# A change to a kernel

A Trainium2 kernel in raw Bass. Each change is traced through the code before it is run; then its result is given, and at the end why.

## The inputs

The reference program's inputs, by name, type and shape:

~~~text
x: float32 [4, 512, 512]
ctx_512: float32 [4, 1601, 128]
L0_attn_wq: float32 [512, 512]
L0_attn_wk: float32 [512, 256]
L0_attn_wv: float32 [512, 256]
L0_attn_wo: float32 [512, 512]
L0_xattn_Wq: float32 [512, 512]
L0_xattn_Wkv_expand: float32 [1024, 128]
L0_xattn_Wout: float32 [512, 512]
L0_ffn_weight1: bfloat16 [1408, 512]
L0_ffn_weight2: bfloat16 [1408, 512]
L0_ffn_weight3: bfloat16 [512, 1408]
~~~

## The kernel

This version passes the check below. Parts that the changes do not touch are left out, as marked.

~~~python
from contextlib import ExitStack
import concourse.bass as bass
from concourse import mybir
F32, F32R, BF16, I32 = mybir.dt.float32, mybir.dt.float32r, mybir.dt.bfloat16, mybir.dt.int32
ALU = mybir.AluOpType
ACT = mybir.ActivationFunctionType
AX = mybir.AxisListType
P = 128
B, S, D = 4, 512, 512
NH, HD = 16, 32
NP = NH // 2
KT = D // P
TT = S // P
L = 128
FF = 1408
FT = FF // P
SCALE = float(HD) ** -0.5
# ... lines 18 to 25 left out
class Chain:
    def __init__(self, eng, sem, base=0):
        self.eng, self.sem, self.base, self.n = eng, sem, base, 0
# ... lines 29 to 32 left out
    def need(self, n=None):
        self.eng.wait_ge(self.sem, self.base + (self.n if n is None else n))
def nf4_stage(nc, w_nat, wq_dram, w_self, xt_dram, wh, wl, xin, xh, xl):
    W, NB, E = 3, FF * D // 64, FF * D // P
# ... lines 37 to 40 left out
    GW = W * E // NG
    GB, GK = GW // 512, GW // 64
    NT = len(NF4_UPTO)
    RING = 5
    HT = GW // P // 2
    MAGIC = 12582912.0
    assert NT % RING == 0 and NG % 2 == 1 and W * E % NG == 0
    flat = nc.dram_tensor("nf4_scalers", (W, NB), BF16).ap()
    flatq = nc.dram_tensor("nf4_scalers_q", (W, NB), BF16).ap()
    ctx = ExitStack()
    with ctx:
        def sb(name, shape, dt):
            return ctx.enter_context(nc.sbuf_tensor(f"nf4_{name}", shape, dt))
        def sem(name):
            return ctx.enter_context(nc.semaphore(f"nf4_{name}"))
        nat = sb("nat", [P, W * E], BF16)
        scal = sb("scal", [P, W * C], BF16)
        rec = sb("rec", [P, W * C], F32)
        dqn = sb("dqn", [P, W * C], BF16)
        tot = sb("tot", [P, W], F32)
        onesq = sb("ones", [P, P], F32)
        ident = sb("ident", [P, P], BF16)
        mean = sb("mean", [P, W], BF16)
        meanf = sb("meanf", [P, W], F32)
        sc = sb("sc", [SB, W, SPB, 64], BF16)
        cen = sb("cen", [SB, W, SPB, 64], BF16)
        amax = sb("amax", [SB, W, SPB], BF16)
        ramax = sb("ramax", [SB, W, SPB], F32)
        qf = sb("qf", [SB, W, SPB], BF16)
        rqf = sb("rqf", [SB, W, SPB], F32)
        qs = sb("qs", [SB, W, SPB, 64], BF16)
        qr = sb("qr", [SB, W, SPB, 64], F32)
        dq = sb("dq", [SB, W, SPB, 64], BF16)
# ... lines 74 to 77 left out
        ws = sb("w_self", [P, KT, wh.shape[2]], F32)
        acc = ctx.enter_context(nc.psum_tensor("nf4_acc", [P, 2, GB * 512], F32))
        tp = ctx.enter_context(nc.psum_tensor("nf4_tp", [P, 2, 512], F32))
        nat_in = [sem(f"nat_in{w}") for w in range(W)]
# ... lines 82 to 85 left out
        ws_in, hi_ok, lo_ok = sem("w_self_in"), sem("w_hi_ok"), sem("w_lo_ok")
# ... lines 87 to 104 left out
        def blocks(t, g):
            at = g * GK
            v = t[:, at:at + GK] if isinstance(g, int) else t[:, bass.ds(at, GK)]
            return v[:, :, None].broadcast_to([P, GK, 64])
        @block.sync
        def _(sp):
            for w in range(W):
                sp.dma_start(nat[:, E * w:E * w + E], w_nat[w]).then_inc(nat_in[w], 16)
            for w in range(W):
                sp.wait_ge(scal_ok, w + 1)
                sp.dma_start(flat_rows(flat, w), by_row(scal, w)).then_inc(flat_out, 16)
            sp.wait_ge(flat_out, 16 * W)
# ... lines 117 to 119 left out
            sp.wait_ge(dq_ok, W)
            sp.dma_start(flatq.rearrange("w (p s k) -> p w s k", p=SB, s=SPB), dq[:, :, :, :]).then_inc(flatq_out, 16)
            sp.wait_ge(flatq_out, 16)
            for w in range(W):
# ... lines 124 to 126 left out
            def stage(g, parity, before):
                sp.wait_ge(tp_free, g * 2 + 4)
                at = g * GW
                sp.dma_start(wq_dram[:, at:at + GW] if isinstance(g, int) else wq_dram[:, bass.ds(at, GW)],
# ... lines 131 to 136 left out
        def _(pool):
# ... lines 138 to 143 left out
            def divide(g, parity):
                at = g * GW
                v = nat[:, at:at + GW] if isinstance(g, int) else nat[:, bass.ds(at, GW)]
# ... lines 147 to 151 left out
            for kt in range(KT):
                pool.wait_ge(hi_ok, kt + 1)
                pool.tensor_tensor(wl[:, kt, :], ws[:, kt, :], wh[:, kt, :].bitcast(F32), ALU.subtract).then_inc(lo_ok, 1)
            pool.wait_ge(lo_ok, KT)
# ... lines 156 to 166 left out
        def _(pe):
            pe.wait_ge(const_ok, 2)
            pe.wait_ge(tot_ok, 1)
            nc.tensor.matmul(tp[:, 0, 0:W], onesq[:, :], tot[:, :], start=True, stop=True).then_inc(sum_ok, 1)
            pe.sem_inc(step_used, RING)
            pe.sem_inc(tp_full, 4)
            def transposes(g, parity):
                pe.wait_ge(round_ok, g + 3)
                for h in range(2):
                    pe.wait_ge(tp_free, g * 2 + (h + 1))
                    for j in range(HT):
                        at = P * (HT * h + j)
                        last = nc.tensor.transpose(tp[:, h, :].bitcast(BF16)[:, P * j:P * j + P],
                                                   wr[:, parity, at:at + P], ident[:, :])
                    last.then_inc(tp_full, 1)
            def stage(g, parity, before, first=False):
                for k in range(NT):
# ... lines 184 to 186 left out
                    for b in range(GB):
                        at = slice(512 * b, 512 * b + 512)
                        last = nc.tensor.matmul(acc[:, parity, at], ident[:, :], steps[:, k % RING, at],
                                                start=k == 0, stop=k == NT - 1)
                    last.then_inc(step_used, 1)
# ... lines 192 to 197 left out
        def _(act):
# ... lines 199 to 206 left out
            for kt in range(KT):
# ... lines 208 to 213 left out
        def _(dve):
            V = nc.vector
            ch = Chain(dve, seq)
            for w in range(W):
                dve.wait_ge(nat_in[w], 16)
                V.tensor_reduce(scal[:, cols(w)], nat[:, E * w:E * w + E].rearrange("p (c k) -> p c k", k=64),
                                AX.X, ALU.max, apply_absolute_value=True).then_inc(scal_ok, 1)
            dve.wait_ge(scal_ok, W)
            V.reduce_sum(tot[:, :], scal[:, :].rearrange("p (w c) -> p w c", w=W), AX.X).then_inc(tot_ok, 1)
            V.reciprocal(rec[:, :], scal[:, :]).then_inc(rec_ok, 1)
            def round_trip(g, parity):
                dve.wait_ge(dqn_in, 16 * W)
# ... lines 226 to 241 left out
            ch.tick(V.tensor_scalar(mean[:, :], tp[:, 0, 0:W], 1.0 / NB, None, ALU.mult))
# ... lines 243 to 246 left out
            for w in range(W):
                ch.tick(V.tensor_scalar(cen[:, w], sc[:, w], meanf[0:SB, w:w + 1], None, ALU.subtract))
            ch.need()
            ch.tick(V.tensor_reduce(amax[:, :, :], cen[:, :, :, :], AX.X, ALU.max, apply_absolute_value=True))
# ... lines 251 to 256 left out
            for w in range(W):
# ... lines 258 to 263 left out
            for w in range(W):
                ch.tick(V.tensor_tensor(dq[:, w], qr[:, w], rqf[:, w, :, None].broadcast_to([SB, SPB, 64]), ALU.mult))
            ch.need()
            for w in range(W):
# ... lines 268 to 272 left out
def attention_stage(nc, tag, cross, weights, x_dram, xt_dram, ctx_dram, rope_dram, out_dram):
    NQ = KT
    NK = 4 if cross else 2
    DV = 512 if cross else 256
    WW = 1024 if cross else 1536
    NS = 5 if cross else 4
    LEAD = 2
    SLOTS = 4
    KS = 2 if cross else 1
    STK = 16 * (6 + 3 * KS)
    PW = 1536 if cross else 2048
    VU = DV * TT // 1024
# ... lines 285 to 289 left out
        wv_at, wo_at = (lambda kt: (kt, 768)), (lambda g: (g, 1024))
    KC = 1 if cross else KT
    NEXT = {2: ["x0", "x1"], 3: ["q0"], 4: ["k0"], 5: ["k1"], 6: ["q1"]} if cross else \
        {2: ["q0"], 3: ["k0"], 4: ["q1"]}
    RAW = [what for p in sorted(NEXT) for what in NEXT[p]]
    VALUES = [f"v{u}" for u in range(VU)]
# ... lines 296 to 308 stand in the diff
            return m * ST_PER + (ST_PRO + (ST_BATCH if more else ST_LAST).index(what) + 1)
        if isinstance(m, int) and m == 0:
# ... lines 311 to 323 stand in the diff
    with ctx:
        def sb(name, shape, dt):
            return ctx.enter_context(nc.sbuf_tensor(f"{tag}_{name}", shape, dt))
        def sem(name):
            return ctx.enter_context(nc.semaphore(f"{tag}_{name}"))
        if cross:
            wh = sb("w_hi", [P, NS, WW], F32R)
            wl = sb("w_lo", [P, NS, WW], F32R)
            xh = sb("x_hi", [P, KT, S], F32R)
            xl = sb("x_lo", [P, KT, S], F32R)
# ... lines 334 to 345 left out
            rtab = sb("rope_tab", [P, 2, S], F32)
        qh = sb("q_hi", [P, NQ, S], F32R)
        ql = sb("q_lo", [P, NQ, S], F32R)
        kh = sb("k_hi", [P, NK, S], F32R)
        kl = sb("k_lo", [P, NK, S], F32R)
        vv = sb("v", [P, TT, DV], F32)
# ... lines 352 to 358 stand in the diff
        pvr = sb("pv_raw", [P, 2, S], F32)
        sumT = sb("sum_T", [P, S], F32)
        rcp = sb("rcp", [P, 16], F32)
        rcpT = sb("rcp_T", [P, S], F32)
        oh = sb("o_hi", [P, NQ, S], F32R)
        ol = sb("o_lo", [P, NQ, S], F32R)
# ... lines 365 to 370 left out
        ones = sb("ones", [P, HD], F32)
        sco = ctx.enter_context(nc.psum_tensor(f"{tag}_scores", [P, 2, 512], F32))
        stt = ctx.enter_context(nc.psum_tensor(f"{tag}_scores_T", [P, 2, 1024], F32))
        pv = ctx.enter_context(nc.psum_tensor(f"{tag}_pv", [P, 2, 512], F32))
        w_in = [sem(f"w_in{s}") for s in range(KT + 2)] if cross else []
        w_hi_ok, w_lo_ok = sem("w_hi_ok"), sem("w_lo_ok")
# ... lines 377 to 379 left out
        c_in, c_split = sem("c_in"), sem("c_split")
        cut = sem("cut")
        swapped, turned, summed = sem("swapped"), sem("raw_cos"), sem("rope_sum")
        hi_ok, o_hi = sem("raw_hi_ok"), sem("o_hi_ok")
        stk = [sem(f"stack_in{s}") for s in range(SLOTS)]
        mro = [sem(f"mrow_in{s}") for s in range(SLOTS)]
# ... lines 386 to 392 stand in the diff
        CONSTS = 5 if cross else 3
        block = ctx.enter_context(nc.Block())
        def loop(eng, body):
            with eng.Fori(0, B - 1) as n:
                body(n, True)
            body(B - 1, False)
# ... lines 399 to 407 stand in the diff
            for i in range(PARTS):
                if i == PARTS - 1:
                    sp.wait_ge(w_in[i - 1], 16)
                sp.dma_start(part_buffer(i), weight_part(weights.rearrange("s p c -> p s c"), i)).then_inc(w_in[i], 16)
            if not cross:
                sp.dma_start(rtab[:, :, :], rope_dram).then_inc(tab_in, 16)
            def load_stacks(m, p, free=None):
                s = p % SLOTS
                tiles = ("q0" if p < 4 else "q1", "k1" if cross and p >= 4 else "k0")
                count = cut_count(m, max(tiles, key=RAW.index))
                if free is not None:
                    sp.wait_ge(st_full, free)
                    sp.sem_inc(slots_free, 1)
                for lo in range(2):
                    if lo:
                        sp.wait_ge(cut, count)
                    elif cross:
                        sp.wait_ge(st_free, st_count(m, max(tiles, key=RAW.index)))
                    else:
                        sp.wait_ge(hi_ok, count)
                    for r in range(2):
                        at = 64 * (p % 2) + HD * r
                        for row, src in ((64, ql),) if lo else ((0, qh), (32, qh)):
                            sp.dma_start(qst[row:row + HD, s, r, :].bitcast(F32),
                                         src[at:at + HD, p // 2, :].bitcast(F32)).then_inc(stk[s], 16)
                    for r in range(KS):
                        at, g = (64 * (p % 2) + HD * r, p // 2) if cross else (HD * (p % 4), p // 4)
                        for row, src in ((32, kl),) if lo else ((0, kh), (64, kh)):
                            sp.dma_start(kst[row:row + HD, s, r, :].bitcast(F32),
                                         src[at:at + HD, g, :].bitcast(F32)).then_inc(stk[s], 16)
            def step(m, p, more):
                if p + SLOTS < NP or more:
                    load_stacks(*((m, p + SLOTS) if p + SLOTS < NP else (m + 1, p + SLOTS - NP)),
                                st_count(m, ("exp", p, 1, 1), more))
# ... lines 442 to 446 left out
            for p in range(SLOTS):
                load_stacks(0, p)
            for p in EARLY:
                step(0, p, True)
            sp.sem_inc(y_out, 32)
            def body(n, more):
                for p in LATE:
                    step(n, p, more)
                if more:
                    for p in EARLY:
                        step(n + 1, p, True)
                store(n)
            loop(sp, body)
            sp.wait_ge(y_out, 32 * B + 32)
        @block.gpsimd
        def _(pool):
# ... lines 463 to 467 left out
            def load_context(m, free=None):
                if free is not None:
# ... lines 470 to 506 left out
            def rotate(m, what):
# ... lines 508 to 511 left out
                pool.wait_ge(st_free, st_count(m, what))
# ... lines 513 to 520 left out
            def lo_of_o(m, g):
                pool.wait_ge(o_hi, m * NQ + (g + 1))
# ... lines 523 to 532 left out
                pool.dma_start(y[:, :, :], x_dram[n].rearrange("(t p) d -> p t d", p=P)).then_inc(res_in, 16)
            def body(n, more):
                if more and cross:
                    load_x(n + 1)
                    load_context(n + 1, (c_split, n + 1))
                if more and not cross:
                    load_turned(n + 1)
# ... lines 540 to 545 stand in the diff
                        lo_of_o(n, p // 2 - 1)
                    if more and not cross:
                        for what in NEXT.get(p, []):
                            rotate(n + 1, what)
                lo_of_o(n, NQ - 1)
            loop(pool, body)
        @block.tensor
        def _(pe):
            T = nc.tensor
            def body(n, more, first=False):
                sc_base = 0 if first else SC_PRO
                st_base = 0 if first else ST_PRO
                nsc, nst = [0], [0]
                def sc_bank():
                    i = nsc[0]
                    nsc[0] += 1
                    if not first or i >= 2:
                        pe.wait_ge(sc_free, n * SC_PER + (sc_base + i - 1))
                    return sco[:, (sc_base + i) % 2, :]
                def st_bank():
                    i = nst[0]
                    nst[0] += 1
                    if not first or i >= 2:
                        pe.wait_ge(st_free, n * ST_PER + (st_base + i - 1))
                    return stt[:, (st_base + i) % 2, :]
                def products(out, a_hi, a_lo, b_hi, b_lo, start, stop):
                    T.matmul(out, a_hi, b_hi, start=start, stop=False)
                    T.matmul(out, a_hi, b_lo, start=False, stop=False)
                    return T.matmul(out, a_lo, b_hi, start=False, stop=stop)
                def maxima(m, p, units):
                    s = p % SLOTS
                    if 0 in units:
                        pe.wait_ge(stk[s], m * (2 * STK) + STK * (p // SLOTS + 1))
                    for u in units:
                        r, t = u // TT, u % TT
                        width = max(256, P * (t + 1)) if cross else S
                        bank = sc_bank()
                        last = T.matmul(bank[:, 0:width], qst[0:96, s, r, P * t:P * t + P],
                                        kst[0:96, s, r if cross else 0, 0:width], start=True, stop=not cross)
                        if cross:
                            last = T.matmul(bank[:, P * t:P * t + P], ident16[:, :], cmask[:, :], start=False, stop=True)
                        last.then_inc(sc_full, 1)
                def turn_maxima(m, p):
                    bank = sc_bank()
# ... lines 590 to 596 stand in the diff
                    for i in range(2):
                        t = 2 * h + i
                        q0, at = ((0, 0), (128, 512), (256, 0), (256, 256))[t] if cross else (0, 512 * i)
                        last = T.matmul(bank[:, at:at + S - q0], kst[0:98, s, r if cross else 0, P * t:P * t + P],
                                        qst[0:98, s, r, q0:S], start=True, stop=not cross)
                        if cross:
                            at += P if t == 3 else 0
                            last = T.matmul(bank[:, at:at + P], cmask[:, :], ident16[:, :], start=False, stop=True)
# ... lines 605 to 624 stand in the diff
                    for i in range(2):
                        for kt in range(KT):
                            c = 512 * i + P * kt
                            last = T.transpose(bank[:, c:c + P], xin[:, 2 * h + i, P * kt:P * kt + P], ident[:, :])
                    last.then_inc(st_full, 1)
                def project(m, what):
                    g0, of_context = 2 * int(what[1]), cross and what[0] == "k"
                    bank = st_bank()
                    if of_context:
                        pe.wait_ge(c_split, m + 1)
                    elif cross:
# ... lines 636 to 638 left out
                    kc = KC if what[0] == "k" else KT
                    for i in range(2):
                        for kt in range(kc):
                            s, c = (wk_at if what[0] == "k" else wq_at)(kt, g0 + i)
                            a_hi, a_lo = (chi[:, :], clo[:, :]) if of_context else (xh[:, kt, :], xl[:, kt, :])
                            last = products(bank[:, 512 * i:512 * i + 512], wh[:, s, c:c + P], wl[:, s, c:c + P],
                                            a_hi, a_lo, kt == 0, kt == kc - 1)
                    last.then_inc(st_full, 1)
                def project_values(m):
                    if cross:
                        pe.wait_ge(c_split, m + 1)
                    for u in range(VU):
                        bank = st_bank()
                        for i in range(TT // VU):
                            t = (TT // VU) * u + i
                            for kt in range(KC):
# ... lines 655 to 657 left out
                                last = products(bank[:, DV * i:DV * i + DV], a_hi, a_lo, wh[:, s, c:c + DV],
                                                wl[:, s, c:c + DV], kt == 0, kt == KC - 1)
                        last.then_inc(st_full, 1)
                def project_out(m):
                    for t0 in range(0, TT, 2):
                        banks = [sc_bank(), sc_bank()]
                        for gs in (range(NQ - 1), (NQ - 1,)):
                            pe.wait_ge(o_ok, m * NQ + gs[-1] + 1)
                            for i in range(2):
                                c = P * (t0 + i)
                                for g in gs:
                                    s, w0 = wo_at(g)
                                    last = products(banks[i], oh[:, g, c:c + P], ol[:, g, c:c + P], wh[:, s, w0:w0 + D],
                                                    wl[:, s, w0:w0 + D], g == 0, g == NQ - 1)
                                if gs[-1] == NQ - 1:
                                    last.then_inc(sc_full, 1)
                def make(m, what):
                    if what[0] == "x":
                        turn_x(m, int(what[1]))
                    else:
                        project(m, what)
                def step(m, p, ahead):
                    back = (m, p - 1) if p > 0 else None if first else (m - 1, NP - 1)
                    if first and p == 0:
# ... lines 682 to 701 stand in the diff
                if first:
                    pe.wait_ge(const_ok, 1)
                    for what in RAW:
                        if cross and what == "q0":
                            pe.wait_ge(w_hi_ok, PARTS - 1)
                            pe.wait_ge(w_lo_ok, PARTS - 1)
                        make(0, what)
                    pe.wait_ge(const_ok, CONSTS)
                    if cross:
                        pe.wait_ge(w_lo_ok, PARTS)
                    maxima(0, 0, range(8))
                    turn_maxima(0, 0)
                    maxima(0, 1, range(8))
                    for p in EARLY:
                        step(0, p, False if p + LEAD >= NP else True)
                    assert (nsc[0], nst[0]) == (SC_PRO, ST_PRO), (nsc, nst)
                    return
                for p in LATE:
                    step(n, p, more)
                if more:
                    for p in EARLY:
# ... lines 723 to 729 stand in the diff
            loop(pe, body)
        @block.scalar
        def _(act):
            def hi_of_weights(i):
                act.wait_ge(w_in[i], 16)
                nc.scalar.activation(weight_part(wh, i), part_buffer(i), ACT.Copy).then_inc(w_hi_ok, 1)
            for i in range(PARTS - 1):
                hi_of_weights(i)
            def body(n, more, first=False):
                nst = [0]
                def full():
                    i = nst[0]
                    nst[0] += 1
                    act.wait_ge(st_full, n * ST_PER + ((0 if first else ST_PRO) + i + 1))
                    return stt[:, ((0 if first else ST_PRO) + i) % 2, :]
                def evacuate(m, what):
                    bank = full()
                    if what[0] == "x":
                        for i in range(2):
                            t = 2 * int(what[1]) + i
                            nc.scalar.activation(xh[:, :, P * t:P * t + P],
                                                 bank[:, 512 * i:512 * i + 512].rearrange("p (k c) -> p k c", c=P), ACT.Copy)
                    if cross and what[0] != "x":
                        hi, g0 = qh if what[0] == "q" else kh, 2 * int(what[1])
                        if not first:
                            for s in range(SLOTS):
                                act.wait_ge(stk[s], (m - 1) * (2 * STK) + STK * (g0 // 2 + 1))
                        nc.scalar.activation(hi[:, g0:g0 + 2, :], bank.rearrange("p (a c) -> p a c", a=2), ACT.Copy)
# ... lines 758 to 763 left out
                    nc.scalar.activation(raw[:, :], bank, ACT.Copy).then_inc(st_free, 1)
                def values(m):
                    for u in range(VU):
                        bank = full()
                        if u == 0 and not first:
                            act.wait_ge(pv_done, m * NP)
                        k = TT // VU
                        nc.scalar.activation(vv[:, k * u:k * u + k, :].rearrange("p a c -> p (a c)"), bank,
                                             ACT.Copy).then_inc(st_free, 1)
                def load_maxima(m, p):
                    act.wait_ge(sc_free, rows_count(m, p))
                    for part in range(2):
                        act.dma_start(qst[96 + part:97 + part, p % SLOTS].rearrange("o r (t c) -> o (r t) c", c=P).bitcast(F32),
                                      mrow[8 * part:8 * part + 8, p % 2, :].bitcast(F32)).then_inc(mro[p % SLOTS], 16)
# ... lines 778 to 808 stand in the diff
                            evacuate(m + 1, what)
                if first:
                    if not cross:
                        act.sem_inc(x_hi, 2)
                    for what in RAW:
                        evacuate(0, what)
                        if what == "x1":
                            hi_of_weights(PARTS - 1)
                    load_maxima(0, 0)
                    if cross:
                        act.wait_ge(w_lo_ok, PARTS)
                    nc.scalar.activation(pvr[:, 0, 0:HD], ones[:, :], ACT.Copy).then_inc(pv_free, 1)
                    for p in EARLY:
                        step(0, p, True)
                    return
                for p in LATE:
                    step(n, p, more)
                if more:
                    for p in EARLY:
                        step(n + 1, p, True)
                else:
                    copy_weighed(n, NQ - 1)
# ... lines 831 to 833 left out
        def _(dve):
            V = nc.vector
            def body(n, more, first=False, base=0):
                ch = Chain(dve, seq, base)
                nsc = [0]
                def full():
                    i = nsc[0]
                    nsc[0] += 1
                    dve.wait_ge(sc_full, n * SC_PER + ((0 if first else SC_PRO) + i + 1))
                    return sco[:, ((0 if first else SC_PRO) + i) % 2, :]
                def lo_of_weights(i):
                    dve.wait_ge(w_hi_ok, i + 1)
                    V.tensor_tensor(weight_part(wl, i), part_buffer(i), weight_part(wh, i).bitcast(F32),
                                    ALU.subtract).then_inc(w_lo_ok, 1)
# ... lines 848 to 852 left out
                def cut_raw(m, what):
                    dve.wait_ge(st_free, st_count(m, what))
# ... lines 855 to 865 left out
                def swap_waits(m, what):
                    dve.wait_ge(st_free, st_count(m, what))
# ... lines 868 to 872 left out
                def rotate_first(what):
# ... lines 874 to 877 left out
                    dve.wait_ge(st_free, st_count(0, what))
# ... lines 879 to 890 left out
                    V.tensor_copy(hi[:, 2 * int(what[1]):2 * int(what[1]) + 2, :], rsum[:, :, :]).then_inc(hi_ok, 1)
                def hi_of_raw(m, what):
                    g0 = 2 * int(what[1])
                    hi = qh if what[0] == "q" else kh
                    dve.wait_ge(summed, cut_count(m, what))
                    if not first:
# ... lines 897 to 908 stand in the diff
                    hi = mparts[:, p % 2, 0:8]
                    ch.tick(V.tensor_scalar(hi, mx[:, p % 2, :], -1.0, None, ALU.mult))
                    ch.need()
                    V.scalar_tensor_tensor(mparts[:, p % 2, 8:16], mx[:, p % 2, :], -1.0, hi.bitcast(F32),
                                           ALU.mult, ALU.subtract).then_inc(m_ok, 1)
                def rows(m, p):
                    bank = full()
                    if not (isinstance(m, int) and m == 0 and p < 2):
                        q = (p - 2) % NP
                        dve.wait_ge(mro[q % SLOTS], (m if p >= 2 else m - 1) * 64 + 32 * (q // SLOTS + 1))
                    V.tensor_copy(mrow[:, p % 2, :], bank[0:16, 0:P]).then_inc(sc_free, 1)
                def normalise(m, g):
                    dve.wait_ge(pv_free, m * NQ + (g + 2))
# ... lines 922 to 933 left out
                def add_residual(m):
                    dve.wait_ge(res_in, m * 16 + 16)
                    for t in range(TT):
                        bank = full()
                        V.tensor_tensor(y[:, t, :], bank, y[:, t, :], ALU.add).then_inc(sc_free, 1)
                        dve.wait_ge(sc_free, n * SC_PER + (SC_PRO + nsc[0]))
# ... lines 940 to 942 left out
                def layer_norm(ts):
# ... lines 944 to 946 left out
                    for t in ts:
                        last = V.tensor_scalar(y[:, t, :], y[:, t, :], mv[:, t, 0:1], nwt[:, 1, t:t + 1],
                                               ALU.subtract, ALU.mult)
                        if t < ts[-1]:
                            ch.tick(last)
                        else:
                            last.then_inc(ln_ok if t == TT - 1 else ln_half, 1)
                def step(m, p, ahead):
                    turn = (m, p + 1) if p + 1 < NP else (m + 1, 0) if ahead else None
# ... lines 956 to 961 stand in the diff
                        swap(m + 1, what)
# ... lines 963 to 970 stand in the diff
                        cut_raw(m + 1, "x0")
                    if p in (2, 4, 6):
                        normalise(m, p // 2 - 1)
                    if p == 0 and not first:
                        normalise(m - 1, NQ - 1)
                        add_residual(m - 1)
                    if p == 1 and not first:
                        layer_norm(range(TT // 2, TT))
                    if ahead:
                        if cross and p == 3:
                            split_context(m + 1)
                if first:
                    for i in range(PARTS - 1):
                        lo_of_weights(i)
                    if cross:
                        split_context(0)
                    for what in RAW:
                        if cross:
                            cut_raw(0, what)
                            if what == "x1":
# ... lines 991 to 999 stand in the diff
                for p in LATE:
                    step(n, p, more)
                if more:
                    for p in EARLY:
                        step(n + 1, p, True)
                else:
                    normalise(n, NQ - 1)
# ... lines 1007 to 1011 left out
            with dve.Fori(0, B - 1) as n:
                used = body(n, True, base=n * SEQ_PER + start)
                assert used == SEQ_PER, used
            body(B - 1, False, base=(B - 1) * SEQ_PER + start)
# ... lines 1016 to 1036 left out
def ffn_stage(nc, wq_dram, x_dram, out_dram):
    E = FF * KT
    TURN = 4
# ... lines 1040 to 1043 left out
    with ctx:
        def sb(name, shape, dt):
            return ctx.enter_context(nc.sbuf_tensor(f"ffn_{name}", shape, dt))
        def sem(name):
            return ctx.enter_context(nc.semaphore(f"ffn_{name}"))
# ... lines 1049 to 1051 left out
        w3 = sb("w3", [P, FT, KT, P], F32R)
        xin = sb("x_in", [P, TT, D], F32)
        xraw = sb("x_turned", [P, KT, S], F32)
        xh = sb("x_hi", [P, KT, S], F32R)
        xl = sb("x_lo", [P, KT, S], F32R)
# ... lines 1057 to 1068 left out
        py = ctx.enter_context(nc.psum_tensor("ffn_py", [P, TT, 512], F32))
# ... lines 1070 to 1080 left out
        def columns(w, part):
            cut_at = P * KT * FIRST
            return slice(E * w, E * w + cut_at) if part == 0 else slice(E * w + cut_at, E * w + E)
        A_PRO, B_PRO = len(A_TURNS), len(B_TURNS)
# ... lines 1085 to 1088 left out
        def loop(eng, body):
            with eng.Fori(0, B - 1) as n:
                body(n, True)
            body(B - 1, False)
        @block.sync
        def _(sp):
            sp.dma_start(xin[:, :, :], x_dram[0].rearrange("(t p) d -> p t d", p=P)).then_inc(x_in, 16)
            for part in range(2):
                if part == 1:
                    sp.wait_ge(x_in, 16)
                for w in range(2):
                    at = columns(w, part)
                    sp.dma_start(wb[:, at], wq_dram[:, at]).then_inc(w_in[2 * part + w], 16)
# ... lines 1102 to 1115 left out
            sp.wait_ge(y_out, 16 * B + 16)
# ... lines 1117 to 1123 left out
        def _(pe):
            T = nc.tensor
# ... lines 1126 to 1133 left out
            def turn(m, n, first):
                pe.wait_ge(x_in, m * 16 + 16)
                for kt in range(KT):
                    a = kt in A_TURNS
                    at = 0 if first else TURN + 1
                    bank = a_bank(n, at + kt, first) if a else b_bank(n, at + kt - A_PRO, first)
                    for t in range(TT):
                        last = T.transpose(bank[:, P * t:P * t + P], xin[:, t, P * kt:P * kt + P], ident[:, :])
                    last.then_inc(a_full if a else b_full, 1)
            def hidden(w, bank, f, full):
                i = 0
                for kt in range(KT):
                    for x in (xh, xl):
                        last = T.matmul(bank, w[:, P * (KT * f + kt):P * (KT * f + kt) + P], x[:, kt, :],
                                        start=i == 0, stop=i == 2 * KT - 1)
                        i += 1
                last.then_inc(full, 1)
            def contribute(n, f):
# ... lines 1152 to 1155 left out
                for t in range(TT):
                    for i, part in enumerate((hhi, hlo)):
                        last = T.matmul(py[:, t, :], part[:, f % 2, P * t:P * t + P], w3[:, f].rearrange("p t c -> p (t c)"),
                                        start=f == 0 and i == 0, stop=f == FT - 1 and i == 1)
                last.then_inc(y_done, 1)
            pe.wait_ge(const_ok, 1)
            turn(0, 0, True)
            pe.wait_ge(w_ok, 2)
            def body(n, more):
                pe.wait_ge(x_hi_ok, n + 1)
                pe.wait_ge(x_lo_ok, n + 1)
                for f in range(FT):
# ... lines 1168 to 1171 left out
                    if more and f == TURN:
                        turn(n + 1, n, False)
# ... lines 1174 to 1178 left out
        def _(act):
            A = nc.scalar
            def turned(n, at, first):
                for j, kt in enumerate(A_TURNS):
                    act.wait_ge(a_full, n * A_USES + ((0 if first else A_PRO) + at + j + 1))
                    A.activation(xraw[:, kt, :], pa[:, ((0 if first else A_PRO) + at + j) % 2, :],
# ... lines 1185 to 1193 left out
            A.activation(w3[:, :, :, :], wb[:, 2 * E:3 * E].rearrange("p (t f c) -> p f t c", t=KT, f=FT), ACT.Copy).then_inc(w_ok2, 1)
# ... lines 1195 to 1207 left out
        def _(dve):
            V = nc.vector
            def turned(n, at, first):
                dve.wait_ge(b_full, n * B_USES + ((0 if first else B_PRO) + at + 1))
                V.tensor_copy(xraw[:, 3, :], pb[:, ((0 if first else B_PRO) + at) % 2, :]).then_inc(b_free, 1)
# ... lines 1213 to 1217 left out
            for part in range(2):
                for w in range(2):
                    at, to = columns(w, part), columns(0, part)
                    dve.wait_ge(w_in[2 * part + w], 16)
                    V.tensor_copy(wd[w][:, to], wb[:, at]).then_inc(w_ok, 1)
# ... lines 1223 to 1234 left out
            def normalise(ch):
                reciprocal_sqrt(V, ch, mv[:, :, 1], nwt, nwi)
                for t in range(TT):
                    last = V.tensor_scalar(y[:, t, :], y[:, t, :], mv[:, t, 0:1], nwt[:, 1, t:t + 1],
                                           ALU.subtract, ALU.mult)
                    last.then_inc(ln_ok if t == TT - 1 else seq, 1)
# ... lines 1241 to 1273 left out
            with dve.Fori(0, B - 1) as n:
                used = body(n, True, n * SEQ_PER + start)
                assert used == SEQ_PER, used
            body(B - 1, False, (B - 1) * SEQ_PER + start)
def build(nc, x, xt, ctx_t, w_self, w_cross, rope, w_nat, out):
    x1 = nc.dram_tensor("x_after_self", (B, S, D), F32).ap()
    x2 = nc.dram_tensor("x_after_cross", (B, S, D), F32).ap()
    wq = nc.dram_tensor("w_nf4", (P, 3 * FF * KT), BF16).ap()
    with ExitStack() as ctx:
        made = [ctx.enter_context(nc.sbuf_tensor(name, [P, KT, width], dt)) for name, width, dt in (
# ... lines 1284 to 1289 left out
def _rope_tables():
    import numpy as np
    inv = (1.0 / 10000.0 ** (np.arange(0, HD, 2, dtype=np.float32) / np.float32(HD))).astype(np.float32)
    ang = np.arange(S, dtype=np.float32)[:, None] * inv[None, :]
    c, s = np.cos(ang).astype(np.float32).T, np.sin(ang).astype(np.float32).T
    cos, sin = np.repeat(c, 2, axis=0), np.repeat(s, 2, axis=0)
    sin[0::2] *= -1.0
    tab = np.stack([np.tile(cos, (P // HD, 1)), np.tile(sin, (P // HD, 1))], axis=1)
# ... lines 1298 to 1323 left out
        args.append(nc.dram_tensor(name, a.shape, mybir.dt.from_np(a.dtype), kind="ExternalInput").ap())
# ... lines 1325 to 1328 left out
~~~

## The check

Each version is built for the chip and then run in the instruction-level simulator with its race detector on. The run must end, and the outputs must be finite and agree with the reference within bounds. A version can fail by a data race, a semaphore race, a deadlock, NaN or inf, wrong values, a read of memory that it has not written, or a refusal by the build. The simulator fills memory that was never written with NaN and refuses most reads of bytes that still belong to an earlier tile.

## Change 1, to the kernel above

~~~diff
--- before.py
+++ after.py
@@ -296,13 +296,19 @@
     ROT = 2
     EARLY, LATE = range(ROT), range(ROT, NP)
     def exps(p):
-        return [("exp", p, r, h) for r in range(2) for h in range(2)]
+        return [("exp", p, h, r) for h in range(2) for r in range(2)]
     TAIL = exps(0) + VALUES + exps(1)
     ST_FIRST = RAW + TAIL
     ST_LAST = [u for p in LATE for u in exps(p)]
     ST_BATCH = [u for p in LATE for u in exps(p) + NEXT.get(p, [])] + TAIL
     ST_PRO, ST_PER = len(ST_FIRST), len(ST_BATCH)
-    SC_PRO, SC_PER = 9 * (LEAD + ROT) - 1, NP * 9 + TT
+    TURNED = [("max", 0), ("max", 1), ("rows",)] + [("max", u) for u in range(2, 8)]
+    def banks_of(p):
+        return [(what[0], (p + (1 if what[0] == "rows" else LEAD)) % NP) for what in TURNED]
+    SC_TAIL = banks_of(0) + [("out", t) for t in range(TT)] + banks_of(1)
+    SC_FIRST = [("max", 0)] * 8 + [("rows", 0)] + [("max", 1)] * 8 + banks_of(0) + banks_of(1)
+    SC_BATCH = [u for p in LATE for u in banks_of(p)] + SC_TAIL
+    SC_PRO, SC_PER = len(SC_FIRST), len(SC_BATCH)
     assert ST_PER % 2 == 0 and SC_PER % 2 == 0
     def st_count(m, what, more=True):
         if isinstance(what, tuple) and what[1] >= ROT:
@@ -311,13 +317,12 @@
             return ST_FIRST.index(what) + 1
         return m * ST_PER + (ST_PRO - ST_PER + ST_BATCH.index(what) + 1)
     def rows_count(m, p):
-        step = p - 1
-        if step >= ROT:
-            return m * SC_PER + (SC_PRO + 9 * (step - ROT) + 1)
+        at = SC_BATCH.index(("rows", p)) + 1
+        if p > ROT:
+            return m * SC_PER + (SC_PRO + at)
         if isinstance(m, int) and m == 0:
-            return 8 + 1 if p == 0 else 8 * LEAD + 2 + 9 * step
-        at = 9 * (NP - 1 - ROT) if p == 0 else 9 * (NP - ROT + step) + (TT if step > 0 else 0)
-        return m * SC_PER + (SC_PRO - SC_PER + at + 1)
+            return SC_FIRST.index(("rows", p)) + 1
+        return m * SC_PER + (SC_PRO - SC_PER + at)
     def cut_count(m, what):
         return m * len(RAW) + (RAW.index(what) + 1)
     ctx = ExitStack()
@@ -352,7 +357,7 @@
         raw = sb("raw", [P, 1024], F32)
         qst = sb("q_stack", [P, SLOTS, 2, S], F32R)
         kst = sb("k_stack", [P, SLOTS, KS, S], F32R)
-        pt = sb("probs", [P, 2, 2, PW], F32)
+        pt = sb("probs", [P, 2, PW], F32)
         mx = sb("mx", [P, 2, 8], F32)
         mparts = sb("m_parts", [P, 2, 16], F32R)
         mrow = sb("m_rows", [16, 2, P], F32R)
@@ -386,7 +391,7 @@
         sc_full, sc_free = sem("sc_full"), sem("sc_free")
         st_full, st_free = sem("st_full"), sem("st_free")
         m_ok = sem("m_ok")
-        pv_done, pv_free = sem("pv_done"), sem("pv_free")
+        pv_half, pv_done, pv_free = sem("pv_half"), sem("pv_done"), sem("pv_free")
         ln_half = sem("ln_half")
         o_ok, res_in, ln_ok, y_out = sem("o_ok"), sem("res_in"), sem("ln_ok"), sem("y_out")
         seq, pseq = sem("seq"), sem("pool_seq")
@@ -399,9 +404,10 @@
         def weight_part(t, i):
             return t[:, KT:KT + 1, :] if i == 0 else t[:, i - 1:i, 0:512] if i <= KT else t[:, 0:KT, 512:1024]
         def part_buffer(i):
-            at, slices, width = (0, 1, WW) if i == 0 else (WW + 512 * (i - 1), 1 if i <= KT else KT, 512)
-            v = pt[:, :, :, :].rearrange("p a b c -> p (a b c)")
-            return v[:, at:at + slices * width].rearrange("p (s c) -> p s c", s=slices)
+            if i > KT:
+                return y[:, :, :]
+            at, width = (0, WW) if i == 0 else (WW + 512 * (i - 1), 512)
+            return pt[:, :, :].rearrange("p a b -> p (a b)")[:, at:at + width].rearrange("p (s c) -> p s c", s=1)
         PARTS = KT + 2 if cross else 0
         @block.sync
         def _(sp):
@@ -540,6 +546,8 @@
                     lo_of_x(n + 1)
                 pool.wait_ge(const_ok, CONSTS)
                 pool.wait_ge(y_out, n * 32 + 32)
+                if cross:
+                    pool.wait_ge(w_lo_ok, PARTS)
                 load_residual(n)
                 for p in LATE:
                     if p % 2 == 0:
@@ -590,7 +598,7 @@
                     pe.wait_ge(m_ok, m * NP + (p + 1))
                     T.transpose(bank[0:16, 0:P], mparts[:, p % 2, :].bitcast(F32), ident[:, :]).then_inc(sc_full, 1)
                 def scores(m, p, u):
-                    s, r, h = p % SLOTS, u // 2, u % 2
+                    s, h, r = p % SLOTS, u // 2, u % 2
                     if u == 0:
                         pe.wait_ge(mro[s], m * 64 + 32 * (p // SLOTS + 1))
                     bank = st_bank()
@@ -605,20 +613,21 @@
                     last.then_inc(st_full, 1)
                 def weigh(m, p, t):
                     if t == 0:
-                        what = VALUES[-1] if p == 0 else ("exp", p, 1, 1)
-                        pe.wait_ge(st_free, st_count(m, what, more))
+                        pe.wait_ge(st_free, st_count(m, VALUES[-1] if p == 0 else ("exp", p, 0, 1), more))
                         if p % 2 == 0:
                             pe.wait_ge(pv_free, m * NQ + (p // 2 + 1))
+                    if t == 2:
+                        pe.wait_ge(st_free, st_count(m, ("exp", p, 1, 1), more))
                     q0, at = ((0, 0), (128, 512), (256, 1024), (384, 1408))[t] if cross else (0, 512 * t)
                     for sums in range(2):
                         for r in range(2):
                             c = HD * ((2 * p + r) if cross else p)
                             j = 2 * ((p + sums) % 2) + r
                             lhs = ones[:, :] if sums else vv[:, t, c:c + HD]
-                            last = T.matmul(pv[HD * j:HD * j + HD, sums, q0:S], lhs, pt[:, p % 2, r, at:at + S - q0],
+                            last = T.matmul(pv[HD * j:HD * j + HD, sums, q0:S], lhs, pt[:, r, at:at + S - q0],
                                             start=(t == 0), stop=(t == TT - 1))
-                    if t == TT - 1:
-                        last.then_inc(pv_done, 1)
+                    if t % 2:
+                        last.then_inc(pv_half if t == 1 else pv_done, 1)
                 def turn_x(m, h):
                     bank = st_bank()
                     pe.wait_ge(x_in, m * 16 + 16)
@@ -682,20 +691,28 @@
                         back = None
                     turn = (m, p + 1) if p + 1 < NP else (m + 1, 0) if ahead else None
                     fore = (m, p + LEAD) if p + LEAD < NP else (m + 1, p + LEAD - NP) if ahead else None
-                    for unit in "S0 W0 R0 S1 M0 W1 S2 M1 M2 W2 M3 S3 M4 M5 W3 M6 M7".split():
-                        kind, u = unit[0], int(unit[1])
-                        if kind == "S":
-                            scores(m, p, u)
-                        elif kind == "W" and back:
-                            weigh(*back, u)
-                        elif kind == "R" and turn:
-                            turn_maxima(*turn)
-                        elif kind == "M" and fore:
-                            maxima(*fore, (u,))
+                    def run(units):
+                        for unit in units.split():
+                            kind, u = unit[0], int(unit[1])
+                            if kind == "S":
+                                scores(m, p, u)
+                            elif kind == "B" and back:
+                                weigh(*back, u)
+                            elif kind == "W":
+                                weigh(m, p, u)
+                            elif kind == "R" and turn:
+                                turn_maxima(*turn)
+                            elif kind == "M" and fore:
+                                maxima(*fore, (u,))
+                    run("S0 M0 S1 M1 R0 B2 B3 M2 M3 S2 M4 S3 M5")
                     if p == 0:
+                        run("M6 M7")
                         project_values(m)
                         if not first:
                             project_out(m - 1)
+                        run("W0 W1")
+                    else:
+                        run("W0 W1 M6 M7")
                     if ahead:
                         for what in NEXT.get(p, []):
                             make(m + 1, what)
@@ -723,7 +740,7 @@
                         step(n + 1, p, True)
                     assert (nsc[0], nst[0]) == (SC_PER, ST_PER), (nsc, nst)
                 else:
-                    for t in range(TT):
+                    for t in range(2, TT):
                         weigh(n, NP - 1, t)
                     project_out(n)
             body(0, True, first=True)
@@ -778,31 +795,32 @@
                 def hi_of_x(m, h):
                     act.wait_ge(x_in, m * 16)
                     nc.scalar.activation(xh[:, 2 * h:2 * h + 2, :], xin[:, 2 * h:2 * h + 2, :], ACT.Copy).then_inc(x_hi, 1)
-                def exponentials(m, p, ahead):
-                    for r in range(2):
-                        for h in range(2):
-                            bank = full()
-                            if r == 0 and h == 0 and not (first and p < 2):
-                                act.wait_ge(pv_done, m * NP + (p - 1))
-                            w = (896, 512)[h] if cross else 1024
-                            nc.scalar.activation(pt[:, p % 2, r, 1024 * h:1024 * h + w], bank[:, 0:w], ACT.Exp,
-                                                 scale=SCALE).then_inc(st_free, 1)
-                            if not cross and p == 2 and ahead and r == 0:
-                                hi_of_x(m + 1, h)
-                        if r == 0 and (p + 1 < NP or ahead):
-                            load_maxima(*((m, p + 1) if p + 1 < NP else (m + 1, 0)))
+                def exponential(m, p, h, r):
+                    bank = full()
+                    if r == 0 and not (first and p == 0):
+                        act.wait_ge(pv_done if h else pv_half, m * NP + p)
+                    w = (896, 512)[h] if cross else 1024
+                    nc.scalar.activation(pt[:, r, 1024 * h:1024 * h + w], bank[:, 0:w], ACT.Exp,
+                                         scale=SCALE).then_inc(st_free, 1)
                 def copy_weighed(m, g):
                     act.wait_ge(pv_done, m * NP + (2 * g + 2))
                     if not (isinstance(m, int) and m == 0 and g == 0):
                         act.wait_ge(o_ok, m * NQ + g)
                     nc.scalar.activation(pvr[:, :, :], pv[:, :, :], ACT.Copy).then_inc(pv_free, 1)
                 def step(m, p, ahead):
-                    exponentials(m, p, ahead)
+                    for r in range(2):
+                        exponential(m, p, 0, r)
                     if p in (2, 4, 6):
                         copy_weighed(m, p // 2 - 1)
+                    if p == 0 and not first:
+                        copy_weighed(m - 1, NQ - 1)
+                    if p + 1 < NP or ahead:
+                        load_maxima(*((m, p + 1) if p + 1 < NP else (m + 1, 0)))
+                    for r in range(2):
+                        exponential(m, p, 1, r)
+                        if not cross and p == 2 and ahead:
+                            hi_of_x(m + 1, r)
                     if p == 0:
-                        if not first:
-                            copy_weighed(m - 1, NQ - 1)
                         values(m)
                     if ahead:
                         for what in NEXT.get(p, []):
@@ -897,12 +915,11 @@
                         for s in range(SLOTS):
                             dve.wait_ge(stk[s], (m - 1) * (2 * STK) + STK * ((1 if what == "k0" else g0 // 2) + 1))
                     V.tensor_copy(hi[:, g0:g0 + 2, :], rsum[:, :, :]).then_inc(hi_ok, 1)
-                def maxima(p):
-                    for r in range(2):
-                        for t in range(TT):
-                            bank = full()
-                            out = mx[:, p % 2, 4 * r + t:4 * r + t + 1]
-                            V.reduce_max(out, bank[:, 0:P * (t + 1)] if cross else bank, AX.X).then_inc(sc_free, 1)
+                def maxima(p, units):
+                    for u in units:
+                        t = u % TT
+                        bank = full()
+                        V.reduce_max(mx[:, p % 2, u:u + 1], bank[:, 0:P * (t + 1)] if cross else bank, AX.X).then_inc(sc_free, 1)
                     return nsc[0]
                 def cut_maxima(p, uses):
                     dve.wait_ge(sc_free, n * SC_PER + ((0 if first else SC_PRO) + uses))
@@ -956,6 +973,9 @@
                     rotated = [] if cross or not ahead else NEXT.get(p - 1, [])
                     for what in rotated:
                         swap_waits(m + 1, what)
+                    fore = (p + LEAD) % NP if p + LEAD < NP or ahead else None
+                    if fore is not None:
+                        maxima(fore, range(2))
                     if turn:
                         rows(*turn)
                     for what in rotated:
@@ -963,8 +983,8 @@
                     for what in NEXT.get(p - 1, []) if cross and ahead else ():
                         if what != "x0":
                             cut_raw(m + 1, what)
-                    if p + LEAD < NP or ahead:
-                        cut_maxima((p + LEAD) % NP, maxima((p + LEAD) % NP))
+                    if fore is not None:
+                        cut_maxima(fore, maxima(fore, range(2, 8)))
                     for what in rotated:
                         hi_of_raw(m + 1, what)
                     if cross and p == 2 and ahead:
@@ -991,9 +1011,9 @@
                                 lo_of_weights(PARTS - 1)
                         else:
                             rotate_first(what)
-                    cut_maxima(0, maxima(0))
+                    cut_maxima(0, maxima(0, range(8)))
                     rows(0, 0)
-                    cut_maxima(1, maxima(1))
+                    cut_maxima(1, maxima(1, range(8)))
                     for p in EARLY:
                         step(0, p, True)
                     return ch.n
~~~

### Trace

1. The diff, hunk by hunk.
- Counting hunk: `exps(p)` is ordered by h, then r. `TURNED`, `banks_of`, `SC_FIRST`, `SC_BATCH` replace the arithmetic for `sco` uses. `rows_count` now takes indices in those lists.
- `pt` loses its `p % 2` dimension: [P, 2, PW].
- New semaphore `pv_half`.
- `part_buffer`: the last weight part goes to `y`, and pool waits `w_lo_ok` before `load_residual`.
- `scores` and `weigh`: u is split into (h, r). t == 2 gets its own wait. t == 1 increments `pv_half`, t == 3 `pv_done`.
- PE `step`: two runs of units; W0 and W1 move into their own step, B2 and B3 into the next. The last batch's tail weighs t = 2, 3 only.
- ScalarE: `exponential` per (h, r); `copy_weighed` and `load_maxima` move between the halves.
- VectorE: `maxima(p, units)`; units 0 and 1 come before `rows`, 2 to 7 after.

2. Weight staging. In the cross stage PW = 1536, so `pt` holds 3072 floats. Part 0 takes 0..1024, and parts 1 to 4 take 512 each, ending at 1024 + 2048 = 3072. Part 5 is `y[:, :, :]`, used with D columns over TT tiles, so 4 x 512, which matches `t[:, 0:KT, 512:1024]`. Can the residual DMA overwrite it early? `pool.wait_ge(w_lo_ok, PARTS)` precedes `load_residual(n)`, and the sixth `w_lo_ok` follows the last reader on VectorE, which itself waited for ScalarE's `w_hi_ok`. The first exponential into `pt` sits behind `act.wait_ge(w_lo_ok, PARTS)`. Both reuses are ordered.

3. Does single-buffered `pt` lose data? The h = 0 write for p waits `pv_half >= m * NP + p`; `weigh(m, p-1, 1)` brings it to exactly m * 8 + p. The h = 1 write waits `pv_done` at the same number, reached at `weigh(m, p-1, 3)`. For p = 0 of batch m the number is 8m, the whole previous batch. Only p = 0 in the prologue skips the wait, and nothing has been weighed then. The r = 1 write follows its r = 0 wait on the same queue, and that wait covers both r, since each t weighs both. WAR is covered.

4. RAW on `pt`: t = 0 waits `("exp", p, 0, 1)`, or `VALUES[-1]` for p = 0, which follows all of `exps(0)` in `TAIL`. t = 2 waits `("exp", p, 1, 1)`. Ranges: cross t = 0, 1 read 0..896, the first half's width; t = 2, 3 read 1024..1280 and 1408..1536, inside 1024 + 512. Self reads 512t. B2 reads the upper half while ScalarE writes the lower: disjoint bytes.

5. `pv` banks. Step p even: B3 finishes p-1, `copy_weighed(m, p//2-1)` waits `pv_done`, then W0 waits `pv_free >= m*NQ + p//2 + 1`. For m = 0, p = 2: the prologue gives 1, the copy of g = 0 gives 2, and the wait is 2. ScalarE reaches that copy after two h = 0 exponentials, which need S0 and S1, both issued before B2. No cycle there, and the copy is separated from the next writes.

6. `sco` order in the first pass. PE: 8 maxima of 0, rows 0, 8 maxima of 1, then step 0: M0 M1 R0 M2..M7, step 1 the same. That is 8+1+8+9+9 = 35 = `SC_PRO`, agreeing with the old 9*4-1. VectorE: `maxima(0)`, `rows(0,0)`, `maxima(1)`, then 0-1, rows, 2-7. The orders match. `rows_count(0, 1)`: 17 + 2 + 1 = 20, where R0 of step 0 is the 20th use. `rows_count(0, 2)` = 29, also right.

7. A middle batch, `more` true. Steps 2 to 7 take 54 uses, then 9 + 4 + 9: 76 = `SC_PER`. Rows 3 comes in step 2 as use 3 of the batch, and `SC_BATCH.index(("rows", 3)) + 1` = 3. Rows 7 comes in step 6: 36 uses from steps 2 to 5, then two maxima, then rows as 39th; index 38, plus 1, is 39. `project_out` comes after M6 M7 of step 0, and `add_residual` after VectorE's maxima of step 0, which is where `SC_TAIL` puts "out". Consistent.

8. The last batch, `body(B - 1, False)`, has `ahead` false, so `SC_BATCH` is not what it executes. Does `rows_count` still hold? On PE `fore` is `(m, p + LEAD) if p + LEAD < NP else (m + 1, ...) if ahead else None`. Steps 2 to 5 have fore 4 to 7: 9 uses each, 36 in all. Step 6: 6 + 2 = 8, not below 8, so `fore` is None and every M unit is skipped. `turn` is (m, 7), so R0 still runs. On VectorE `fore` is None too, so `maxima(fore, range(2))` is skipped and `rows` runs. R0 is therefore use 37 of this batch, not 39.

9. ScalarE in step 6: `if p + 1 < NP or ahead` is true, so `load_maxima(m, 7)` runs, with `act.wait_ge(sc_free, rows_count(m, p))`. As 7 > ROT, the value is `m * SC_PER + (SC_PRO + at)`, at = 39. With m = 3: 3*76 + 35 + 39 = 302. After rows 7 the semaphore holds 228 + 35 + 37 = 300. The old formula gave `9 * (6 - 2) + 1` = 37, hence 300; it was right because rows stood before the maxima.

10. Can two more increments arrive? `sc_free` is incremented by `maxima`, `rows` and `add_residual` in the printed lines. Step 7 in this batch has neither `turn` nor `fore`. `add_residual(3)` needs `sc_full` from `project_out`, which PE issues after step 7. PE's `scores(3, 7, 0)` waits `mro[3] >= 3*64 + 32*2` = 256, and the last 32 come from `load_maxima(3, 7)` itself. So PE stands at `mro[3]`, ScalarE at `sc_free >= 302`, and VectorE cannot get past `normalise(n, NQ - 1)`, since the matching `copy_weighed` is later on ScalarE's queue. The left-out lines could hide an increment, but the PE waits `SC_PRO + i - 1` count uses exactly, so two spare ones would break bank reuse. Earlier rows of this batch (3 to 6, in steps 2 to 5) have full maxima before them and are met.

11. Remaining places. `hi_of_x` still runs at p = 2, after scores that PE issues behind `project_values`. `mx` and `mrow` keep alternating by p % 2. Neither changes the outcome.

12. Weighing. The `pt`, `pv` and `y` reuse closes. The fault is certain on every schedule: in batch 3 of the self stage, which has the same counts (and again in the cross stage), the wait for rows 7 asks for 302 while only 300 can occur. Engines should wait on each other for ever; no earlier race or wrong read was found.

Verdict before the run: it deadlocks (chance of passing: 3 in 100).

### Result

The version deadlocked.

~~~text
DeadlockException: Deadlock detected!
simulate(): machine quiescent with 12 timeline(s) still parked — deadlock:
  Core 0: ACT waits for DVE, DVE waits for ACT.
  The program has branches, so an instruction said to be still to come may never run.
  Core 0: ACT is stuck at I-3112 (DMACopy, kernel.py:793): self_sc_free (Sem155) is 300 and must be >= 302. DVE I-4037 (TensorTensor, kernel.py:955) would add 1, but comes 7 instructions after I-4025, where DVE is stuck; 3 more instructions would add to it.
  Core 0: DVE is stuck at I-4025 (StreamTranspose, kernel.py:939): self_pv_free (Sem161) is 16 and must be >= 17. ACT I-3131 (Activation, kernel.py:809) would add 1, but comes 12 instructions after I-3112, where ACT is stuck.
  Core 0: PE is stuck at I-2633 (EventSemaphore, just before kernel.py:608): self_mrow_in3 (Sem153) is 224 and must be >= 256. ACT I-3112 (D
~~~

## Trying a fix

Steps 8 and 9 found this: self_sc_free stops at 300 where ACT's wait for rows 7 needs 302, leaving DVE short on self_pv_free and PE on self_mrow_in3. `rows_count` needs the last batch's own list, as `st_count` has in `ST_LAST`; empty increments would falsify bank counts.

~~~diff
--- before.py
+++ after.py
@@ -309,4 +309,5 @@
     SC_FIRST = [("max", 0)] * 8 + [("rows", 0)] + [("max", 1)] * 8 + banks_of(0) + banks_of(1)
     SC_BATCH = [u for p in LATE for u in banks_of(p)] + SC_TAIL
+    SC_LAST = [u for p in LATE for u in banks_of(p) if p + LEAD < NP or u == ("rows", p + 1)]
     SC_PRO, SC_PER = len(SC_FIRST), len(SC_BATCH)
     assert ST_PER % 2 == 0 and SC_PER % 2 == 0
@@ -318,5 +319,6 @@
         return m * ST_PER + (ST_PRO - ST_PER + ST_BATCH.index(what) + 1)
     def rows_count(m, p):
-        at = SC_BATCH.index(("rows", p)) + 1
+        uses = SC_LAST if p > ROT and isinstance(m, int) and m == B - 1 else SC_BATCH
+        at = uses.index(("rows", p)) + 1
         if p > ROT:
             return m * SC_PER + (SC_PRO + at)
~~~

`SC_LAST` holds 36 uses from steps 2 to 5, then rows 7, so the last wait becomes 228 + 35 + 37 = 300, which VectorE reaches. Rows 3 to 6 keep their indices, and loop batches carry a register, so they keep `SC_BATCH`. No memory is added. The remaining risk is the cross stage, which runs after the self stage and was hidden: its staging in `y` and narrower `pt` are untested, though their waits close on paper. Chance of passing: 88 in 100.

The patched version passed the check.

The run confirms the patch in both stages as the simulator runs them; the patched version was not run on a chip. It cures the fault: only rows 7 of batch 3 gets a smaller target, the count at which those rows are written, and no overlap or part of the change is given up. The staging in `y` and the single-buffered `pt` passed together with the rest, so neither is proven alone.

## Why change 1 failed

The deciding rule is the code's own count: an index into a list is a wait target only for a batch that executes that list up to the index. Before the change rows preceded the maxima of their step, so the units that the last batch skips all came after rows 7. A chip would hang too: the Trainium skill's page on debugging hangs names unsatisfiable semaphore waits as a cause.

The trace in hindsight. The verdict before the run was right, by the true cause. Step 8 decided it by running the last batch with `ahead` false; steps 9 and 10 hold as well, the first giving the two counts and the second the cycle. Step 10's doubt, whether left-out lines could add to `sc_free`, is settled: none did before the stop. Step 12's claim that the cross stage fails again follows from equal counts but was not run, since the self stage stopped first; the patched version passes both stages. Step 2 took the shape of `y` from its printed uses, since the declaration is left out, and the passing run bears it out.

To carry over. When units are reordered around one whose semaphore count is looked up in a list of a full batch, recount that unit in every batch that skips units of the list, as the last one does here, since skipped work may now stand before it.
